# A change to a kernel

A Trainium2 kernel in Tile for eight cores. Each change is traced through the code before it is run; then its result is given, and at the end why.

## The reference

~~~python
import numpy as np
import jax
import jax.numpy as jnp
def _softmax(x, axis=-1):
    return jax.nn.softmax(x, axis=axis)
def _gelu(x):
    return jax.nn.gelu(x, approximate=True)
def _silu(x):
    return jax.nn.silu(x)
def _sigmoid(x):
    return jax.nn.sigmoid(x)
def _layernorm(x, axis=-1, eps=1e-05):
    m = jnp.mean(x, axis=axis, keepdims=True)
    v = jnp.var(x, axis=axis, keepdims=True)
    return (x - m) / jnp.sqrt(v + eps)
def _scatter_add(tgt, idx, src, axis=0):
    return tgt.at[idx].add(src)
def _segment_sum(src, seg, n):
    return jax.ops.segment_sum(src, seg, n)
kernel_name = 'mk_adaln_d1_jaxref_r4_593f93'
def setup_float32(seed: int=0):
    np.random.seed(seed)
    _w = jnp.asarray
    def _L0_attn_setup():
        import jax, jax.numpy as jnp
        import numpy as np
        HID = 512
        HEADS = 16
        HD = HID // HEADS
        EPS = 1e-06
        def _heads(x, b, s):
            return x.reshape(b, s, HEADS, HD).transpose(0, 2, 1, 3)
        key = jax.random.key(0)
        ks = jax.random.split(key, 9)
        s = 1.0 / np.sqrt(HID)
        return {'hidden_states': jax.random.normal(ks[0], (4, 1024, HID), jnp.float32), 'q_w': jax.random.normal(ks[1], (HID, HID), jnp.float32) * s, 'q_b': jnp.zeros((HID,), jnp.float32), 'k_w': jax.random.normal(ks[2], (HID, HID), jnp.float32) * s, 'k_b': jnp.zeros((HID,), jnp.float32), 'v_w': jax.random.normal(ks[3], (HID, HID), jnp.float32) * s, 'v_b': jnp.zeros((HID,), jnp.float32), 'o_w': jax.random.normal(ks[4], (HID, HID), jnp.float32) * s, 'o_b': jnp.zeros((HID,), jnp.float32)}
    _L0_attn_in = _L0_attn_setup()
    def _L0_ffn_setup():
        import jax, jax.numpy as jnp
        import numpy as np
        B, S, D, H = (4, 512, 512, 2048)
        def fwht(x):
            orig_shape = x.shape
            n = orig_shape[-1]
            x = x.reshape(-1, n)
            h = 1
            while h < n:
                xb = x.reshape(-1, n // (2 * h), 2, h)
                a = xb[:, :, 0, :]
                b = xb[:, :, 1, :]
                x = jnp.stack([a + b, a - b], axis=2).reshape(-1, n)
                h *= 2
            scale = jnp.asarray(1.0 / np.sqrt(n), dtype=x.dtype)
            return (x * scale).reshape(orig_shape)
        key = jax.random.key(0)
        kx, k1, k2, k3 = jax.random.split(key, 4)
        x = jax.random.normal(kx, (B, S, D), dtype=jnp.float32)
        W1 = jax.random.normal(k1, (H, D), dtype=jnp.float32) * (1.0 / np.sqrt(D))
        W2 = jax.random.normal(k2, (D, H), dtype=jnp.float32) * (1.0 / np.sqrt(H))
        W3 = jax.random.normal(k3, (H, D), dtype=jnp.float32) * (1.0 / np.sqrt(D))
        return {'x': x, 'W1': W1, 'W2': W2, 'W3': W3}
    _L0_ffn_in = _L0_ffn_setup()
    _L0_c = _w((lambda *s: np.random.randn(*s).astype(np.float32) * 0.05)(4, 512))
    _L0_wmod = _w((lambda *s: np.random.randn(*s).astype(np.float32) * 0.05)(512, 6 * 512) * 512 ** (-0.5))
    _d = {'L0_attn_hidden_states': _L0_attn_in['hidden_states'], 'L0_attn_q_w': _L0_attn_in['q_w'], 'L0_attn_q_b': _L0_attn_in['q_b'], 'L0_attn_k_w': _L0_attn_in['k_w'], 'L0_attn_k_b': _L0_attn_in['k_b'], 'L0_attn_v_w': _L0_attn_in['v_w'], 'L0_attn_v_b': _L0_attn_in['v_b'], 'L0_attn_o_w': _L0_attn_in['o_w'], 'L0_attn_o_b': _L0_attn_in['o_b'], 'L0_ffn_W1': _L0_ffn_in['W1'], 'L0_ffn_W2': _L0_ffn_in['W2'], 'L0_ffn_W3': _L0_ffn_in['W3'], 'L0_c': _L0_c, 'L0_wmod': _L0_wmod}
    _x0 = _d['L0_attn_hidden_states']
    _d['L0_attn_hidden_states'] = jax.random.normal(jax.random.fold_in(jax.random.key(0), 1), (4, 512, 512), dtype=_x0.dtype)
    del _x0
    return _d
def reference_float32(L0_attn_hidden_states, L0_attn_q_w, L0_attn_q_b, L0_attn_k_w, L0_attn_k_b, L0_attn_v_w, L0_attn_v_b, L0_attn_o_w, L0_attn_o_b, L0_ffn_W1, L0_ffn_W2, L0_ffn_W3, L0_c, L0_wmod):
    def _L0_attn_ref(hidden_states, q_w, q_b, k_w, k_b, v_w, v_b, o_w, o_b):
        import jax, jax.numpy as jnp
        import numpy as np
        HID = 512
        HEADS = 16
        HD = HID // HEADS
        EPS = 1e-06
        def _heads(x, b, s):
            return x.reshape(b, s, HEADS, HD).transpose(0, 2, 1, 3)
        b, s, _ = hidden_states.shape
        q = _heads(hidden_states @ q_w.T + q_b, b, s)
        k = _heads(hidden_states @ k_w.T + k_b, b, s)
        v = _heads(hidden_states @ v_w.T + v_b, b, s)
        qp = jax.nn.elu(q) + 1.0
        kp = jax.nn.elu(k) + 1.0
        kv = jnp.einsum('bhsd,bhse->bhde', kp, v)
        z = jnp.einsum('bhsd,bhd->bhs', qp, kp.sum(axis=2))[..., None]
        attn = jnp.einsum('bhsd,bhde->bhse', qp, kv) / (z + EPS)
        out = attn.transpose(0, 2, 1, 3).reshape(b, s, HID)
        return out @ o_w.T + o_b
    def _L0_ffn_ref(x, W1, W2, W3):
        import jax, jax.numpy as jnp
        import numpy as np
        B, S, D, H = (4, 512, 512, 2048)
        def fwht(x):
            orig_shape = x.shape
            n = orig_shape[-1]
            x = x.reshape(-1, n)
            h = 1
            while h < n:
                xb = x.reshape(-1, n // (2 * h), 2, h)
                a = xb[:, :, 0, :]
                b = xb[:, :, 1, :]
                x = jnp.stack([a + b, a - b], axis=2).reshape(-1, n)
                h *= 2
            scale = jnp.asarray(1.0 / np.sqrt(n), dtype=x.dtype)
            return (x * scale).reshape(orig_shape)
        up_gate = jnp.einsum('bsd,hd->bsh', x, W1)
        up_lin = jnp.einsum('bsd,hd->bsh', x, W3)
        hidden = jax.nn.silu(up_gate) * up_lin
        hidden = fwht(hidden)
        out = jnp.einsum('bsh,dh->bsd', hidden, W2)
        return out
    x = L0_attn_hidden_states
    mod = (_silu(L0_c) @ L0_wmod).reshape(L0_c.shape[0], 6, 1, -1)
    sa, ca, ga, sb, cb, gb = (mod[:, 0], mod[:, 1], mod[:, 2], mod[:, 3], mod[:, 4], mod[:, 5])
    ga = (2 * (ga >= 0) - 1) * jnp.maximum(jnp.abs(ga), 0.25)
    gb = (2 * (gb >= 0) - 1) * jnp.maximum(jnp.abs(gb), 0.25)
    h = _layernorm(x, axis=-1) * (1 + ca) + sa
    x = x + ga * _L0_attn_ref(h, L0_attn_q_w, L0_attn_q_b, L0_attn_k_w, L0_attn_k_b, L0_attn_v_w, L0_attn_v_b, L0_attn_o_w, L0_attn_o_b)
    h = _layernorm(x, axis=-1) * (1 + cb) + sb
    x = x + gb * _L0_ffn_ref(h, L0_ffn_W1, L0_ffn_W2, L0_ffn_W3)
    return x
_drawn_inputs = setup_float32
def setup_float32(seed=0):
    import zlib
    import numpy as np
    out = dict(_drawn_inputs(seed))
    spreads = {'L0_attn_q_b': (0.0, 0.8),
     'L0_attn_k_b': (0.0, 0.8),
     'L0_attn_v_b': (0.0, 0.326),
     'L0_attn_o_b': (0.0, 0.308)}
    factors = {'L0_attn_q_w': 8.0, 'L0_attn_k_w': 8.0, 'L0_attn_v_w': 5.037}
    for name, (base, spread) in spreads.items():
        noise = np.random.default_rng([zlib.crc32(name.encode()), seed]).standard_normal(out[name].shape)
        drawn = base * np.exp(spread * noise) if base else spread * noise
        out[name] = jnp.asarray(drawn.astype(out[name].dtype))
    for name, factor in factors.items():
        out[name] = (out[name] * factor).astype(out[name].dtype)
    return out
def setup_inputs():
    return {k: jnp.asarray(v).astype(jnp.bfloat16) for k, v in setup_float32(0).items()}
def reference(**inputs):
    out = reference_float32(**{k: v.astype(jnp.float32) for k, v in inputs.items()})
    return jax.tree.map(lambda v: v.astype(jnp.bfloat16), out)
~~~

## The kernel

This version passes the check below.

~~~python
import ml_dtypes
import numpy as np
import concourse.bass as bass
import concourse.tile as tile
from concourse import mybir
from concourse.libnrt import PhysicalAddress, get_dma_mask_from_physical, logical_to_physical_core_id
BF = mybir.dt.bfloat16
F32 = mybir.dt.float32
ACTF = mybir.ActivationFunctionType
OP = mybir.AluOpType
P = 128
ET = mybir.EngineType
ALL = ("core_a", "core_b", "hbm")
def input_shard_spec():
    return {
        "L0_attn_hidden_states": (("core_a", "core_b"), "hbm", None),
        "L0_attn_q_w": (ALL, None),
        "L0_attn_k_w": (ALL, None),
        "L0_attn_v_w": (ALL, None),
        "L0_attn_o_w": (ALL, None),
        "L0_ffn_W1": (ALL, None),
        "L0_ffn_W2": (ALL, None),
        "L0_ffn_W3": (ALL, None),
        "L0_wmod": (None, ALL),
    }
def _hadamard(n):
    h = np.ones((1, 1))
    while h.shape[0] < n:
        h = np.block([[h, h], [h, -h]])
    return h
def _consts():
    c = np.zeros((P, 3 * P), np.float32)
    c[:, 0:P] = np.eye(P)
    c[:, P : 2 * P] = np.kron(np.eye(8), _hadamard(16))
    c[:, 2 * P : 3 * P] = _hadamard(P)
    return c.astype(ml_dtypes.bfloat16)
def kernel(tc: tile.TileContext, ins: dict, outs: list) -> None:
    nc = tc.nc
    with tc.manual_schedule(engines={ET.PE, ET.Activation, ET.DVE, ET.Pool, ET.SP}):
        _body(tc, nc, ins, outs)
def _rank_phys(arm, rank):
    return logical_to_physical_core_id(arm.logical - arm.logical % 8 + rank, arm.node_id_4)
def _route(src, dst, node):
    pa = PhysicalAddress.from_phys(dst, node_id=node)
    return {"pid": pa.pnc, "routing_id": pa.rid, "dma_engine_mask": get_dma_mask_from_physical(src, dst)}
def _body(tc, nc, ins, outs):
    out = outs[0]
    x_in = ins["L0_attn_hidden_states"][:, :, :].flatten_outer_dims()
    cst_d = nc.inline_tensor(_consts(), name="cst")
    groups = [list(range(8))]
    V, S, PE = nc.vector, nc.scalar, nc.tensor
    def after(inst, dep):
        tc.add_manual_dep(
            inst.ins,
            dep.ins.name,
            mybir.DependencyInfo(mybir.DependencyClass.Sync, mybir.DependencyReason.DATA),
            reason="late load",
        )
    with tc.sbuf_pool(name="sb", bufs=1) as sb, tc.psum_pool(name="ps", bufs=1) as ps:
        def T(shape, dt, name):
            return sb.tile(shape, dt, name=name)
        def tp(shape):
            return ps.tile(shape, BF, name="mm", tag="mm", bufs=5)
        def mm(shape):
            return ps.tile(shape, F32, name="mm", tag="mm", bufs=5)
        def res(shape):
            return ps.tile(shape, F32, name="res", tag="res", bufs=3)
        identt = T([P, P], BF, "identt")
        cst = T([P, 2 * P], BF, "cst")
        wk = T([64, 512], BF, "wk")
        wv = T([64, 512], BF, "wv")
        wq = T([64, 512], BF, "wq")
        wo = T([64, 512], BF, "wo")
        w1 = T([P, 2, 512], BF, "w1")
        w3 = T([P, 2, 512], BF, "w3")
        w2 = T([P, 8, P], BF, "w2")
        wm = T([P, 4, 384], BF, "wm")
        xt = T([P, 2, 512], BF, "xt")
        ct = T([4, 512], BF, "ct")
        qb4 = T([4, P], BF, "qb4")
        kbz = T([P, 512], BF, "kbz")
        obz = T([P, 512], BF, "obz")
        vbz = T([P, 512], BF, "vbz")
        tiny = T([1, 2], F32, "tiny")
        bd_r = T([P, 4, 4, 33], BF, "bd_r")
        warm = T([P, 512], BF, "warm")
        V.memset(tiny[:], 0.0)
        V.memset(bd_r[:], 0.0)
        V.memset(warm[:], 0.0)
        V.memset(kbz[:], 0.0)
        V.memset(vbz[:], 0.0)
        V.memset(obz[:], 0.0)
        nc.sync.dma_start(out=identt[:], in_=cst_d[:, 0:P])
        S.dma_start(out=ct[:], in_=ins["L0_c"][:, :])
        nc.gpsimd.dma_start(out=wk[:], in_=ins["L0_attn_k_w"][:, :])
        nc.gpsimd.dma_start(out=wm[:], in_=ins["L0_wmod"][:, :].rearrange("(k p) c -> p k c", p=P))
        nc.sync.dma_start(out=xt[:, 0, :], in_=x_in[0:P, :])
        nc.sync.dma_start(out=xt[:, 1, :], in_=x_in[P : 2 * P, :])
        nc.sync.dma_start(out=wv[:], in_=ins["L0_attn_v_w"][:, :])
        nc.sync.dma_start(out=kbz[0:1, :], in_=ins["L0_attn_k_b"][:].rearrange("(k p) -> k p", k=1))
        nc.sync.dma_start(out=qb4[:], in_=ins["L0_attn_q_b"][:].rearrange("(k p) -> k p", p=P))
        nc.sync.dma_start(out=wq[:], in_=ins["L0_attn_q_w"][:, :])
        nc.sync.dma_start(out=wo[:], in_=ins["L0_attn_o_w"][:, :])
        nc.sync.dma_start(out=vbz[0:1, :], in_=ins["L0_attn_v_b"][:].rearrange("(k p) -> k p", k=1))
        nc.sync.dma_start(out=obz[0:1, :], in_=ins["L0_attn_o_b"][:].rearrange("(k p) -> k p", k=1))
        ident = identt[:]
        bdh = cst[:, 0:P]
        h128 = cst[:, P : 2 * P]
        sel = T([P, P], BF, "sel")
        V.memset(sel[:], 0.0)
        V.memset(sel[0:1, :], 1.0)
        nhalf = T([P, 2], F32, "nhalf")
        V.memset(nhalf[:], -0.5)
        vaug = T([P, 2, 16, 33], BF, "vaug")
        V.memset(vaug[:, :, :, 32:33], 1.0)
        bd_l = T([P, 4, 4, 33], BF, "bd_l")
        V.memset(bd_l[:], 0.0)
        S.activation(tiny[:, 1:2], tiny[:, 0:1], ACTF.Silu)
        batch = V.snap(V.partition_id() // 2)
        wkT_l = T([P, 4, 64], BF, "wkT_l")
        wvT_l = T([P, 4, 64], BF, "wvT_l")
        wqT_l = T([P, 4, 64], BF, "wqT_l")
        woT_l = T([P, 4, 64], BF, "woT_l")
        w13T_l = [[T([P, 4, P], BF, f"w13T_l{a}{w}") for w in range(2)] for a in range(2)]
        w2T_l = T([P, 16, 64], BF, "w2T_l")
        mod_l = T([P, 3, 4], F32, "mod_l")
        ych = [(0, 0, 256), (0, 256, 512), (1, 0, 256), (1, 256, 512)]
        y_l = [T([P, hi - lo], BF, f"y_l{c}") for c, (t, lo, hi) in enumerate(ych)]
        wkT = T([P, 8, 4, 64], BF, "wkT")
        wvT = T([P, 8, 4, 64], BF, "wvT")
        wqT = T([P, 4, 8, 64], BF, "wqT")
        woT = T([P, 8, 4, 64], BF, "woT")
        w13T = [[T([P, 8, 4, P], BF, f"w13T{a}{w}") for w in range(2)] for a in range(2)]
        w2T = T([P, 8, 16, 64], BF, "w2T")
        mod_g = T([P, 8, 3, 4], F32, "mod_g")
        y_g = [T([P, 8, hi - lo], BF, f"y_g{c}") for c, (t, lo, hi) in enumerate(ych)]
        with tc.collective(
            replica_groups=groups,
            shared_outs=[t[:] for t in (wkT, wvT, wqT, woT, *w13T[0], *w13T[1], w2T, mod_g, bd_r, *y_g)],
            sems=15,
        ) as cc:
            sems = iter(cc.sems)
            def gather(dst, src, pat):
                s = next(sems)
                inc = cc.remote_dma_broadcast_einops(dst[:], src, remote_sem=s, repeat=pat)
                cc.wait_inc(s, inc, acquire=[dst[:]])
            def copy(eng, dst, src):
                return (V.tensor_copy if eng == 0 else S.copy)(dst, src)
            def prep4(nat, rows, dst, eng):
                pt = tp([P, 4, rows])
                for i in range(4):
                    PE.transpose(pt[:, i, :], nat[:, i * P : (i + 1) * P], ident[0:rows, 0:rows])
                src = pt[:] if len(dst.shape) == 3 else pt[:].rearrange("p a (w c) -> p w a c", w=2)
                return copy(eng, dst, src)
            def prep_tr(nat):
                pt = tp([P, 4, P])
                for i in range(4):
                    PE.transpose(pt[:, i, :], nat[:, i * P : (i + 1) * P], ident)
                return pt
            def fill(n):
                pf = mm([P, 512])
                for _ in range(n):
                    PE.matmul(pf[:], warm[:, 0:P], warm[:], start=True, stop=True)
            fill(4)
            ksem = next(sems)
            def k_gather(p0):
                return cc.remote_dma_broadcast_einops(wkT[p0 : p0 + 64], wkT_l[p0 : p0 + 64], remote_sem=ksem, repeat="R p a b -> S p R a b")
            st1 = T([P, 2, 6], F32, "st1")
            mv1 = T([P, 2, 2], F32, "mv1")
            rs1 = T([P, 2], F32, "rs1")
            n1 = T([P, 2, 512], BF, "n1")
            def ln_stat(src, t, st, mv, rs):
                V.bn_stats(st[:, t, :], src)
                V.bn_aggr(mv[:, t, :], st[:, t, :])
                V.tensor_scalar(rs[:, t : t + 1], mv[:, t, 1:2], 1e-5, None, OP.add)
                nc.gpsimd.tensor_tensor(rs[:, t : t + 1], rs[:, t : t + 1], nhalf[:, t : t + 1], OP.pow)
            def ln_apply(src, dst, t, mv, rs):
                return V.tensor_scalar(dst[:, t, :], src, mv[:, t, 0:1], rs[:, t : t + 1], OP.subtract, OP.mult)
            sc = T([4, 512], BF, "sc")
            S.activation(sc[:], ct[:], ACTF.Silu)
            S.activation(tiny[:, 1:2], tiny[:, 0:1], ACTF.Exp)
            scT = T([P, 4, 4], BF, "scT")
            pt = tp([P, 4, 4])
            for k in range(4):
                PE.transpose(pt[:, k, :], sc[:, k * P : (k + 1) * P], ident[0:4, 0:4])
            copy(0, scT[:], pt[:])
            prep4(wk, 64, wkT_l[:], 0)
            kinc = k_gather(0)
            fill(2)
            ln_stat(xt[:, 0, :], 0, st1, mv1, rs1)
            pm = mm([P, 3, 4])
            for j in range(3):
                for k in range(4):
                    PE.matmul(pm[:, j, :], wm[:, k, j * P : (j + 1) * P], scT[:, k, :], start=(k == 0), stop=(k == 3))
            copy(1, mod_l[:], pm[:])
            gather(mod_g, mod_l[:], "R p a b -> S p R a b")
            kinc += k_gather(64)
            cc.wait_inc(ksem, kinc, acquire=[wkT[:]])
            prep4(wv, 64, wvT_l[:], 1)
            prep4(wq, 64, wqT_l[:], 1)
            pks = [res([P, 512]) for _ in range(2)]
            for t in range(2):
                PE.matmul(pks[t][:], sel[:], kbz[:], start=True, stop=False)
            ln_stat(xt[:, 1, :], 1, st1, mv1, rs1)
            gather(wvT, wvT_l[:], "R p a b -> S p R a b")
            ln_apply(xt[:, 0, :], n1, 0, mv1, rs1)
            ln_apply(xt[:, 1, :], n1, 1, mv1, rs1)
            gather(wqT, wqT_l[:], "R p a c -> S p a R c")
            mod = T([P, 24], F32, "mod")
            mg = mod_g[:].rearrange("p r j b -> p (r j) b")
            V.tensor_copy(mod[:], mg[:, :, bass.ds(batch, 1)].rearrange("p a b -> p (a b)"))
            modv = mod[:].rearrange("p (c i) -> p c i", c=6)
            sc1 = T([P, 2, 4], F32, "sc1")
            V.tensor_scalar(sc1[:], modv[:, 1:5:3, :], 1.0, None, OP.add)
            def hT_tr(n_, t, nv):
                pts = [tp([P, nv, P]), tp([P, 4 - nv, P])]
                for i in range(4):
                    b_ = i >= nv
                    PE.transpose(pts[b_][:, i - b_ * nv, :], n_[:, t, i * P : (i + 1) * P], ident)
                return [pts[i >= nv][:, i - (i >= nv) * nv, :] for i in range(4)]
            def hT_ev(src, t, nv):
                last = None
                for i in range(4):
                    s, b = sc1[:, 0, i : i + 1], modv[:, 0, i : i + 1]
                    o = hT[:, i, t * P : (t + 1) * P]
                    if i >= nv:
                        last = S.activation(o, src[i], ACTF.Identity, bias=b, scale=s)
                    else:
                        V.tensor_scalar(o, src[i], s, b, OP.mult, OP.add)
                return last
            hT = T([P, 4, 256], BF, "hT")
            h0 = hT_tr(n1, 0, 2)
            fill(1)
            h1 = hT_tr(n1, 1, 3)
            hT_ev(h0, 0, 2)
            hT_ev(h1, 1, 3)
            fill(1)
            prep4(wo, 64, woT_l[:], 0)
            gather(woT, woT_l[:], "R p a c -> S p R a c")
            pt = tp([P, 4])
            PE.transpose(pt[:], qb4[:], ident[0:4, 0:4])
            gsel = T([P, 2, 4], F32, "gsel")
            gabs = T([P, 2, 4], F32, "gabs")
            gcol = T([P, 2, 4], BF, "gcol")
            gm = modv[:, 2:6:3, :]
            V.tensor_scalar(gsel[:], gm, 0.0, 0.5, OP.is_ge, OP.subtract)
            V.scalar_tensor_tensor(gabs[:], gm, -1.0, gm, OP.mult, OP.max)
            V.tensor_scalar(gabs[:], gabs[:], 0.25, 2.0, OP.max, OP.mult)
            V.tensor_tensor(gcol[:], gsel[:], gabs[:], OP.mult)
            qbc = T([P, 3, 4], F32, "qbc")
            V.tensor_scalar(qbc[:, 0, :], pt[:], -1.0, None, OP.mult)
            V.tensor_scalar(qbc[:, 1, :], pt[:], 1.0, None, OP.add)
            V.tensor_copy(qbc[:, 2, :], pt[:])
            gbc = [T([P, 512], BF if n == 0 else F32, f"gbc{n}") for n in range(3)]
            def gate_mm(n, alloc=mm):
                pg = alloc([P, 512])
                for i in range(4):
                    PE.matmul(pg[:, i * P : (i + 1) * P], gcol[:, n, i : i + 1].to_broadcast([P, P]), ident, start=True, stop=True)
                return pg
            kp = T([P, 2, 512], BF, "kp")
            ke = T([P, 2, 512], BF, "ke")
            pv = [mm([P, 512])]
            pqs = {}
            qpT = T([P, 4, 256], BF, "qpT")
            qe = T([P, 4, 256], BF, "qe")
            gob = T([P, 512], BF, "gob")
            wos = T([P, 4, 8, 64], BF, "wos")
            v16 = "p (h e) -> p h e"
            def k_mm(t):
                for i in range(4):
                    PE.matmul(pks[t][:], hT[:, i, t * P : (t + 1) * P], wkT[:, :, i, :], start=False, stop=(i == 3))
            def k_relu(t):
                return S.activation(ke[:, t, :], pks[t][:], ACTF.Relu, scale=-1.0)
            def k_exp(t):
                S.activation(ke[:, t, :], ke[:, t, :], ACTF.Exp, scale=-1.0)
            def k_max(t):
                V.scalar_tensor_tensor(kp[:, t, :], pks[t][:], 1.0, ke[:, t, :], OP.add, OP.max)
            def q_mm(m):
                pq = pqs[m] = mm([P, 256])
                for i in range(4):
                    PE.matmul(pq[:], wqT[:, i, 2 * m : 2 * m + 2, :].rearrange("p r c -> p (r c)"), hT[:, i, :], start=(i == 0), stop=(i == 3))
            def q_relu(m):
                S.activation(qe[:, m, :], pqs[m][:], ACTF.Relu, bias=qbc[:, 0, m : m + 1], scale=-1.0)
            def q_exp(m):
                S.activation(qe[:, m, :], qe[:, m, :], ACTF.Exp, scale=-1.0)
            def q_max(m):
                V.scalar_tensor_tensor(qpT[:, m, :], pqs[m][:], qbc[:, 1, m : m + 1], qe[:, m, :], OP.add, OP.max)
            def wos_scale(i):
                nc.gpsimd.tensor_tensor(wos[:, i], woT[:, :, i, :], gbc[0][:].rearrange("p (r c) -> p r c", c=64), OP.mult)
            def w13_gather(a, w):
                gather(w13T[a][w], w13T_l[a][w][:], "R p a b -> S p R a b")
            k_mm(0)
            late = k_relu(0)
            k_exp(0)
            for dst, src in (
                (w1[:], ins["L0_ffn_W1"][:, :].rearrange("(a p) i -> p a i", p=P)),
                (w3[:], ins["L0_ffn_W3"][:, :].rearrange("(a p) i -> p a i", p=P)),
                (cst[:], cst_d[:, P : 3 * P]),
                (w2[:], ins["L0_ffn_W2"][:, :].flatten().rearrange("(g p f) -> p g f", p=P, f=P)),
            ):
                after(nc.sync.dma_start(out=dst, in_=src), late)
            k_mm(1)
            k_relu(1)
            k_exp(1)
            PE.matmul(pv[0][:], sel[:], vbz[:], start=True, stop=False)
            pg = gate_mm(0, res)
            for i in range(4):
                PE.matmul(pv[0][:], hT[:, i, 0:P], wvT[:, :, i, :], start=False, stop=(i == 3))
            S.copy(vaug[:, 0, :, 0:32], pv[0][:].rearrange(v16, e=32))
            k_max(0)
            V.tensor_copy(gbc[0][:], pg[:])
            k_max(1)
            q_mm(0)
            q_relu(0)
            q_exp(0)
            wos_scale(0)
            wos_scale(1)
            for h in range(2):
                hs = slice(256 * h, 256 * h + 256)
                pvh = mm([P, 256])
                PE.matmul(pvh[:], sel[:], vbz[:, hs], start=True, stop=False)
                for i in range(4):
                    PE.matmul(pvh[:], hT[:, i, P : 2 * P], wvT[:, 4 * h : 4 * h + 4, i, :], start=False, stop=(i == 3))
                copy(h, vaug[:, 1, 8 * h : 8 * h + 8, 0:32], pvh[:].rearrange(v16, e=32))
            q_max(0)
            V.tensor_tensor(gob[:], gbc[0][:], obz[:], OP.mult)
            q_mm(1)
            q_relu(1)
            pkv = [res([P, 2, 132]) for _ in range(2)]
            for g in range(4):
                for t in range(2):
                    PE.matmul(pkv[g // 2][:, g % 2, :], kp[:, t, g * P : (g + 1) * P], vaug[:, t, 4 * g : 4 * g + 4, :], start=(t == 0), stop=(t == 1))
            for j in range(4):
                sl = slice(32 * j, 32 * j + 32)
                for hf in range(2):
                    copy(hf, bd_l[sl, j, 2 * hf : 2 * hf + 2, :], pkv[hf][sl, :, 33 * j : 33 * j + 33])
            kvsem = next(sems)
            for arm in tc.SwitchCoreId([ET.Pool], n=256):
                rank = arm.logical % 8
                rt = _route(_rank_phys(arm, rank), _rank_phys(arm, rank ^ 1), arm.node_id_4)
                for j in range(4):
                    sl = slice(32 * j, 32 * j + 32)
                    cc.remote_dma(bd_r[sl, j], bd_l[sl, j], remote_sem=kvsem, **rt)
                cc.wait_inc(kvsem, 4 * rt["dma_engine_mask"].bit_count(), acquire=[bd_r[:]])
            q_mm(2)
            q_mm(3)
            pw1 = prep_tr(w1[:, 0, :])
            V.tensor_scalar(qe[:, 2, :], pqs[2][:], qbc[:, 2, 2:3], 0.0, OP.add, OP.min)
            q_exp(1)
            S.activation(qe[:, 2, :], qe[:, 2, :], ACTF.Exp)
            q_relu(3)
            q_exp(3)
            q_max(1)
            q_max(2)
            wos_scale(2)
            wos_scale(3)
            po0 = [res([P, 256]) for _ in range(2)]
            po1 = res([P, 512])
            halves = [(slice(256 * h, 256 * h + 256), slice(4 * h, 4 * h + 4)) for h in range(2)]
            S.copy(w13T_l[0][0][:], pw1[:])
            w13_gather(0, 0)
            S.activation(tiny[:, 1:2], tiny[:, 0:1], ACTF.Sqrt)
            at = T([P, 2, 512], BF, "at")
            atT = T([P, 4, 256], BF, "atT")
            zr = T([P, 2, 16], F32, "zr")
            pas = {}
            def attn_mm(t, hf):
                pa = pas[t, hf] = mm([P, 8, 33])
                for g in range(2):
                    gg = 2 * hf + g
                    for b, bd in enumerate((bd_l, bd_r)):
                        PE.matmul(pa[:, 4 * g : 4 * g + 4, :], qpT[:, gg, t * P : (t + 1) * P], bd[:, :, gg, :], start=(b == 0), stop=(b == 1))
            def z_of(t, hf):
                return zr[:, t, 8 * hf : 8 * hf + 8]
            def z_recip(hf):
                for t in range(2):
                    V.tensor_scalar(z_of(t, hf), pas[t, hf][:, :, 32], 1e-6, None, OP.add)
                for t in range(2):
                    V.reciprocal(z_of(t, hf), z_of(t, hf))
            def at_mul(t, hf):
                V.tensor_tensor(
                    at[:, t, 256 * hf : 256 * hf + 256].rearrange("p (h e) -> p h e", e=32),
                    pas[t, hf][:, :, 0:32],
                    z_of(t, hf).unsqueeze(2).to_broadcast([P, 8, 32]),
                    OP.mult,
                )
            def res_mm(t, h=None):
                p, dsl = (po1, slice(0, 512)) if t == 1 else (po0[h], halves[h][0])
                PE.matmul(p[:], ident, xt[:, t, dsl], start=True, stop=False)
                PE.matmul(p[:], sel[:], gob[:, dsl], start=False, stop=False)
            attn_mm(0, 0)
            attn_mm(1, 0)
            z_recip(0)
            q_max(3)
            res_mm(0, 0)
            res_mm(0, 1)
            attn_mm(0, 1)
            attn_mm(1, 1)
            at_mul(0, 0)
            at_mul(1, 0)
            z_recip(1)
            at_mul(0, 1)
            at_mul(1, 1)
            def u_mm(c):
                pu_ = mm([P, 512])
                for g in range(4):
                    PE.matmul(pu_[:, g * P : (g + 1) * P], w2[:, 4 * c + g, :], bdh, start=True, stop=True)
                return pu_
            def at_tr(pt, t, rng):
                for i in rng:
                    PE.transpose(pt[:, i, :], at[:, t, i * P : (i + 1) * P], ident)
            def at_ev(pt, t):
                S.copy(atT[:, :, t * P : (t + 1) * P], pt[:])
            u = T([P, 1024], BF, "u")
            def u_copy(c, src):
                S.copy(u[:, 512 * c : 512 * c + 512], src[:])
            u_copy(0, u_mm(0))
            pt = tp([P, 4, P])
            at_tr(pt, 0, range(2))
            p11 = prep_tr(w3[:, 1, :])
            V.tensor_copy(w13T_l[1][1][:], p11[:])
            at_tr(pt, 0, range(2, 4))
            at_ev(pt, 0)
            prep4(w3[:, 0, :], P, w13T_l[0][1][:], 0)
            p10 = prep_tr(w1[:, 1, :])
            pt = tp([P, 4, P])
            at_tr(pt, 1, range(4))
            at_ev(pt, 1)
            w13_gather(0, 1)
            V.tensor_copy(w13T_l[1][0][:], p10[:])
            w13_gather(1, 0)
            w13_gather(1, 1)
            for h, (dsl, rsl) in enumerate(halves):
                for i in range(4):
                    PE.matmul(po0[h][:], atT[:, i, 0:P], wos[:, i, rsl, :], start=False, stop=(i == 3))
            pu1 = u_mm(1)
            res_mm(1)
            for i in range(4):
                PE.matmul(po1[:], atT[:, i, P : 2 * P], wos[:, i], start=False, stop=(i == 3))
            pg = gate_mm(1)
            n2 = T([P, 2, 512], BF, "n2")
            st2 = T([P, 2, 2, 6], F32, "st2")
            mv2 = T([P, 2, 2], F32, "mv2")
            rs2 = T([P, 2], F32, "rs2")
            nm2 = T([P, 2], F32, "nm2")
            h2T = T([P, 4, 256], BF, "h2T")
            x2g = T([P, 2, 512], BF, "x2g")
            epsc = T([P, 1], F32, "epsc")
            nc.gpsimd.memset(epsc[:], 1e-5)
            def std2(t):
                S.activation(rs2[:, t : t + 1], mv2[:, t, 1:2], ACTF.Sqrt, bias=epsc[:])
            def w2_mul(c):
                S.mul(w2T_l[:].rearrange("p h d -> p d h")[:, 32 * c : 32 * c + 32, :], pws[c][:], 2048.0 ** -0.5)
            def negmr(t):
                V.scalar_tensor_tensor(nm2[:, t : t + 1], mv2[:, t, 0:1], -1.0, rs2[:, t : t + 1], OP.mult, OP.mult)
            def h2_tr(t, nv):
                pts = [tp([P, n, P]) for n in (nv, 4 - nv) if n]
                for i in range(4):
                    b_ = i >= nv
                    PE.transpose(pts[b_][:, i - b_ * nv, :], n2[:, t, i * P : (i + 1) * P], ident)
                return [pts[i >= nv][:, i - (i >= nv) * nv, :] for i in range(4)]
            def h2_ev(src, t, i, eng):
                s, b = sc1[:, 1, i : i + 1], modv[:, 3, i : i + 1]
                o = h2T[:, i, t * P : (t + 1) * P]
                if eng:
                    S.activation(o, src[i], ACTF.Identity, bias=b, scale=s)
                else:
                    V.tensor_scalar(o, src[i], s, b, OP.mult, OP.add)
            for h in range(2):
                V.bn_stats(st2[:, 0, h, :], po0[h][:])
            V.bn_aggr(mv2[:, 0, :], st2[:, 0])
            std2(0)
            u_copy(1, pu1)
            V.reciprocal(rs2[:, 0:1], rs2[:, 0:1])
            negmr(0)
            V.tensor_scalar(n2[:, 0, 0:256], po0[0][:], mv2[:, 0, 0:1], rs2[:, 0:1], OP.subtract, OP.mult)
            S.activation(n2[:, 0, 256:512], po0[1][:], ACTF.Identity, bias=nm2[:, 0:1], scale=rs2[:, 0:1])
            S.copy(gbc[1][:], pg[:])
            V.bn_stats(st2[:, 1, 0, :], po1[:])
            V.bn_aggr(mv2[:, 1, :], st2[:, 1, 0, :])
            h0 = h2_tr(0, 2)
            pws = [mm([P, 32, 16]) for _ in range(2)]
            for c in range(2):
                PE.matmul(pws[c][:], h128, u[:, 512 * c : 512 * c + 512], start=True, stop=True)
            std2(1)
            for i in range(4):
                h2_ev(h0, 0, i, i // 2)
            V.reciprocal(rs2[:, 1:2], rs2[:, 1:2])
            V.tensor_scalar(n2[:, 1, :], po1[:], mv2[:, 1, 0:1], rs2[:, 1:2], OP.subtract, OP.mult)
            w2_mul(0)
            w2_mul(1)
            gather(w2T, w2T_l[:], "R p a b -> S p R a b")
            S.activation(tiny[:, 1:2], tiny[:, 0:1], ACTF.Silu)
            hid = T([P, 16, 256], BF, "hid")
            sl_ = [T([P, 256], BF, f"silu{i}") for i in range(3)]
            order = [(a, r) for a in range(2) for r in range(8)]
            def up_mm(pu, a, r, sl):
                for w in range(2):
                    for i in range(4):
                        PE.matmul(pu[:, w, sl], w13T[a][w][:, r, i, :], h2T[:, i, sl], start=(i == 0), stop=(i == 3))
            head = []
            for n in range(4):
                if n == 2:
                    h1 = h2_tr(1, 4)
                    for i in range(4):
                        h2_ev(h1, 1, i, 0)
                head.append(mm([P, 2, 256]))
                up_mm(head[n], *order[n], slice(0, P))
            for n in range(4):
                up_mm(head[n], *order[n], slice(P, 2 * P))
            for n, (a, r) in enumerate(order):
                j = 2 * r + a
                if n < 4:
                    pu = head[n]
                else:
                    pu = mm([P, 2, 256])
                    up_mm(pu, a, r, slice(0, 256))
                s = sl_[n % 3]
                S.activation(s[:], pu[:, 0, :], ACTF.Silu)
                V.tensor_tensor(hid[:, j, :], s[:], pu[:, 1, :], OP.mult)
                if n < 8:
                    ps_ = slice(64 * n, 64 * n + 64)
                    V.reciprocal(gbc[2][:, ps_], gbc[1][:, ps_])
                if n in (8, 9):
                    ds_ = halves[n - 8][0]
                    V.tensor_tensor(x2g[:, 0, ds_], po0[n - 8][:], gbc[2][:, ds_], OP.mult)
                if n == 10:
                    V.tensor_tensor(x2g[:, 1, :], po1[:], gbc[2][:], OP.mult)
            for c, (t, lo, hi) in enumerate(ych):
                acc = res([P, hi - lo])
                PE.matmul(acc[:], ident, x2g[:, t, lo:hi], start=True, stop=False)
                for n, (a, r) in enumerate(order):
                    j = 2 * r + a
                    PE.matmul(acc[:], hid[:, j, t * P : (t + 1) * P], w2T[:, lo // 64 : hi // 64, j, :], start=False, stop=(n == 15))
                V.tensor_tensor(y_l[c][:], acc[:], gbc[1][:, lo:hi], OP.mult)
            ysems = [next(sems) for _ in ych]
            for arm in tc.SwitchCoreId([ET.Pool], n=256):
                rank = arm.logical % 8
                src, dst = _rank_phys(arm, rank), _rank_phys(arm, 0)
                for c in range(len(ych)):
                    cc.remote_dma(y_g[c][:, rank, :], y_l[c][:], remote_sem=ysems[c], **_route(src, dst, arm.node_id_4))
                if rank == 0:
                    inc = sum(_route(_rank_phys(arm, r), dst, arm.node_id_4)["dma_engine_mask"].bit_count() for r in range(8))
                    for c in range(len(ych)):
                        cc.wait_inc(ysems[c], inc, acquire=[y_g[c][:]])
        ov = out[:, :, :].flatten_outer_dims().rearrange("(r t p) d -> t p r d", t=2, p=P)
        with tc.If(nc.sync.partition_id() == 0):
          for c, (t, lo, hi) in enumerate(ych):
            nc.sync.dma_start(out=ov[t][:, :, lo:hi], in_=y_g[c][:])
~~~

## The check

Each version is built for the chip and then run in the instruction-level simulator with its race detector on. The run must end, and the outputs must be finite and agree with the reference within bounds. A version can fail by a data race, a semaphore race, a deadlock, NaN or inf, wrong values, a read of memory that it has not written, or a refusal by the build. The simulator fills memory that was never written with NaN and refuses most reads of bytes that still belong to an earlier tile. Tile gives a tile its slot at its first write; tiles of one tag take their slots in the order in which the code first writes them, while other ready work may be reordered; a deadlock over slots is found when the kernel is built. The race detector takes semaphore waits and drains, with what follows from them, as order. Queue order serves between TensorE's matmuls and transposes, except in the row-tile case below; on another engine it does not order a compute instruction's write after an earlier compute instruction's read, whatever the distance. It also counts as data races, when nothing orders them, two engines on one PSUM bank and 32-partition quadrant, reads included; two matmuls from different row tiles of one tiling mode into one bank and quadrant; and two Pool instructions in which different Q7 cores both read or both write the same 16 partitions, the cores being counted from each operand's start partition. A wait on an engine's compute instruction covers its earlier compute instructions. Most reads of SBUF or PSUM bytes last written under another tensor's name are refused, padding included.

## Change 1, to the kernel above

~~~diff
--- before.py
+++ after.py
@@ -247,10 +247,9 @@
             V.scalar_tensor_tensor(gabs[:], gm, -1.0, gm, OP.mult, OP.max)
             V.tensor_scalar(gabs[:], gabs[:], 0.25, 2.0, OP.max, OP.mult)
             V.tensor_tensor(gcol[:], gsel[:], gabs[:], OP.mult)
-            qbc = T([P, 3, 4], F32, "qbc")
-            V.tensor_scalar(qbc[:, 0, :], pt[:], -1.0, None, OP.mult)
+            qbc = T([P, 2, 4], F32, "qbc")
             V.tensor_scalar(qbc[:, 1, :], pt[:], 1.0, None, OP.add)
-            V.tensor_copy(qbc[:, 2, :], pt[:])
+            V.tensor_copy(qbc[:, 0, :], pt[:])
             gbc = [T([P, 512], BF if n == 0 else F32, f"gbc{n}") for n in range(3)]
             def gate_mm(n, alloc=mm):
                 pg = alloc([P, 512])
@@ -259,7 +258,6 @@
                 return pg
             kp = T([P, 2, 512], BF, "kp")
             ke = T([P, 2, 512], BF, "ke")
-            pv = [mm([P, 512])]
             pqs = {}
             qpT = T([P, 4, 256], BF, "qpT")
             qe = T([P, 4, 256], BF, "qe")
@@ -269,29 +267,26 @@
             def k_mm(t):
                 for i in range(4):
                     PE.matmul(pks[t][:], hT[:, i, t * P : (t + 1) * P], wkT[:, :, i, :], start=False, stop=(i == 3))
-            def k_relu(t):
-                return S.activation(ke[:, t, :], pks[t][:], ACTF.Relu, scale=-1.0)
             def k_exp(t):
-                S.activation(ke[:, t, :], ke[:, t, :], ACTF.Exp, scale=-1.0)
+                return S.activation(ke[:, t, :], pks[t][:], ACTF.Exp)
             def k_max(t):
+                V.tensor_scalar(ke[:, t, :], ke[:, t, :], 1.0, None, OP.min)
                 V.scalar_tensor_tensor(kp[:, t, :], pks[t][:], 1.0, ke[:, t, :], OP.add, OP.max)
             def q_mm(m):
                 pq = pqs[m] = mm([P, 256])
                 for i in range(4):
                     PE.matmul(pq[:], wqT[:, i, 2 * m : 2 * m + 2, :].rearrange("p r c -> p (r c)"), hT[:, i, :], start=(i == 0), stop=(i == 3))
-            def q_relu(m):
-                S.activation(qe[:, m, :], pqs[m][:], ACTF.Relu, bias=qbc[:, 0, m : m + 1], scale=-1.0)
             def q_exp(m):
-                S.activation(qe[:, m, :], qe[:, m, :], ACTF.Exp, scale=-1.0)
+                S.activation(qe[:, m, :], pqs[m][:], ACTF.Exp, bias=qbc[:, 0, m : m + 1])
             def q_max(m):
+                V.tensor_scalar(qe[:, m, :], qe[:, m, :], 1.0, None, OP.min)
                 V.scalar_tensor_tensor(qpT[:, m, :], pqs[m][:], qbc[:, 1, m : m + 1], qe[:, m, :], OP.add, OP.max)
             def wos_scale(i):
                 nc.gpsimd.tensor_tensor(wos[:, i], woT[:, :, i, :], gbc[0][:].rearrange("p (r c) -> p r c", c=64), OP.mult)
             def w13_gather(a, w):
                 gather(w13T[a][w], w13T_l[a][w][:], "R p a b -> S p R a b")
             k_mm(0)
-            late = k_relu(0)
-            k_exp(0)
+            late = k_exp(0)
             for dst, src in (
                 (w1[:], ins["L0_ffn_W1"][:, :].rearrange("(a p) i -> p a i", p=P)),
                 (w3[:], ins["L0_ffn_W3"][:, :].rearrange("(a p) i -> p a i", p=P)),
@@ -300,20 +295,20 @@
             ):
                 after(nc.sync.dma_start(out=dst, in_=src), late)
             k_mm(1)
-            k_relu(1)
             k_exp(1)
-            PE.matmul(pv[0][:], sel[:], vbz[:], start=True, stop=False)
+            k_max(0)
+            pv0 = mm([P, 512])
+            PE.matmul(pv0[:], sel[:], vbz[:], start=True, stop=False)
             pg = gate_mm(0, res)
             for i in range(4):
-                PE.matmul(pv[0][:], hT[:, i, 0:P], wvT[:, :, i, :], start=False, stop=(i == 3))
-            S.copy(vaug[:, 0, :, 0:32], pv[0][:].rearrange(v16, e=32))
-            k_max(0)
-            V.tensor_copy(gbc[0][:], pg[:])
+                PE.matmul(pv0[:], hT[:, i, 0:P], wvT[:, :, i, :], start=False, stop=(i == 3))
+            S.copy(gbc[0][:], pg[:])
+            S.copy(vaug[:, 0, :, 0:32], pv0[:].rearrange(v16, e=32))
             k_max(1)
+            wos_scale(0)
+            V.tensor_tensor(gob[:], gbc[0][:], obz[:], OP.mult)
             q_mm(0)
-            q_relu(0)
             q_exp(0)
-            wos_scale(0)
             wos_scale(1)
             for h in range(2):
                 hs = slice(256 * h, 256 * h + 256)
@@ -321,11 +316,12 @@
                 PE.matmul(pvh[:], sel[:], vbz[:, hs], start=True, stop=False)
                 for i in range(4):
                     PE.matmul(pvh[:], hT[:, i, P : 2 * P], wvT[:, 4 * h : 4 * h + 4, i, :], start=False, stop=(i == 3))
-                copy(h, vaug[:, 1, 8 * h : 8 * h + 8, 0:32], pvh[:].rearrange(v16, e=32))
+                S.copy(vaug[:, 1, 8 * h : 8 * h + 8, 0:32], pvh[:].rearrange(v16, e=32))
             q_max(0)
-            V.tensor_tensor(gob[:], gbc[0][:], obz[:], OP.mult)
+            pw1 = prep_tr(w1[:, 0, :])
+            V.tensor_copy(w13T_l[0][0][:], pw1[:])
             q_mm(1)
-            q_relu(1)
+            q_exp(1)
             pkv = [res([P, 2, 132]) for _ in range(2)]
             for g in range(4):
                 for t in range(2):
@@ -342,24 +338,19 @@
                     sl = slice(32 * j, 32 * j + 32)
                     cc.remote_dma(bd_r[sl, j], bd_l[sl, j], remote_sem=kvsem, **rt)
                 cc.wait_inc(kvsem, 4 * rt["dma_engine_mask"].bit_count(), acquire=[bd_r[:]])
+            w13_gather(0, 0)
+            wos_scale(2)
+            wos_scale(3)
             q_mm(2)
             q_mm(3)
-            pw1 = prep_tr(w1[:, 0, :])
-            V.tensor_scalar(qe[:, 2, :], pqs[2][:], qbc[:, 2, 2:3], 0.0, OP.add, OP.min)
-            q_exp(1)
-            S.activation(qe[:, 2, :], qe[:, 2, :], ACTF.Exp)
-            q_relu(3)
+            q_max(1)
+            q_exp(2)
+            q_max(2)
             q_exp(3)
-            q_max(1)
-            q_max(2)
-            wos_scale(2)
-            wos_scale(3)
+            S.activation(tiny[:, 1:2], tiny[:, 0:1], ACTF.Sqrt)
             po0 = [res([P, 256]) for _ in range(2)]
             po1 = res([P, 512])
             halves = [(slice(256 * h, 256 * h + 256), slice(4 * h, 4 * h + 4)) for h in range(2)]
-            S.copy(w13T_l[0][0][:], pw1[:])
-            w13_gather(0, 0)
-            S.activation(tiny[:, 1:2], tiny[:, 0:1], ACTF.Sqrt)
             at = T([P, 2, 512], BF, "at")
             atT = T([P, 4, 256], BF, "atT")
             zr = T([P, 2, 16], F32, "zr")
@@ -390,10 +381,13 @@
                 PE.matmul(p[:], sel[:], gob[:, dsl], start=False, stop=False)
             attn_mm(0, 0)
             attn_mm(1, 0)
+            q_max(3)
             z_recip(0)
-            q_max(3)
             res_mm(0, 0)
             res_mm(0, 1)
+            pw3 = prep_tr(w3[:, 0, :])
+            S.copy(w13T_l[0][1][:], pw3[:])
+            w13_gather(0, 1)
             attn_mm(0, 1)
             attn_mm(1, 1)
             at_mul(0, 0)
@@ -409,32 +403,34 @@
             def at_tr(pt, t, rng):
                 for i in rng:
                     PE.transpose(pt[:, i, :], at[:, t, i * P : (i + 1) * P], ident)
-            def at_ev(pt, t):
-                S.copy(atT[:, :, t * P : (t + 1) * P], pt[:])
+            def at_ev(pt, t, lo, hi):
+                S.copy(atT[:, lo:hi, t * P : (t + 1) * P], pt[:, lo:hi, :])
+            def o_mm0(rng):
+                for h, (dsl, rsl) in enumerate(halves):
+                    for i in rng:
+                        PE.matmul(po0[h][:], atT[:, i, 0:P], wos[:, i, rsl, :], start=False, stop=(i == 3))
             u = T([P, 1024], BF, "u")
             def u_copy(c, src):
                 S.copy(u[:, 512 * c : 512 * c + 512], src[:])
-            u_copy(0, u_mm(0))
-            pt = tp([P, 4, P])
-            at_tr(pt, 0, range(2))
+            pu0 = u_mm(0)
+            pt0 = tp([P, 4, P])
+            at_tr(pt0, 0, range(2))
+            at_ev(pt0, 0, 0, 2)
             p11 = prep_tr(w3[:, 1, :])
+            PE.matmul(po1[:], ident, xt[:, 1, :], start=True, stop=False)
+            pt0b = tp([P, 4, P])
+            at_tr(pt0b, 0, range(2, 4))
+            at_ev(pt0b, 0, 2, 4)
             V.tensor_copy(w13T_l[1][1][:], p11[:])
-            at_tr(pt, 0, range(2, 4))
-            at_ev(pt, 0)
-            prep4(w3[:, 0, :], P, w13T_l[0][1][:], 0)
-            p10 = prep_tr(w1[:, 1, :])
-            pt = tp([P, 4, P])
-            at_tr(pt, 1, range(4))
-            at_ev(pt, 1)
-            w13_gather(0, 1)
-            V.tensor_copy(w13T_l[1][0][:], p10[:])
-            w13_gather(1, 0)
             w13_gather(1, 1)
-            for h, (dsl, rsl) in enumerate(halves):
-                for i in range(4):
-                    PE.matmul(po0[h][:], atT[:, i, 0:P], wos[:, i, rsl, :], start=False, stop=(i == 3))
+            o_mm0(range(2))
+            pt1 = tp([P, 4, P])
+            at_tr(pt1, 1, range(4))
+            at_ev(pt1, 1, 0, 4)
+            o_mm0(range(2, 4))
+            u_copy(0, pu0)
             pu1 = u_mm(1)
-            res_mm(1)
+            PE.matmul(po1[:], sel[:], gob[:], start=False, stop=False)
             for i in range(4):
                 PE.matmul(po1[:], atT[:, i, P : 2 * P], wos[:, i], start=False, stop=(i == 3))
             pg = gate_mm(1)
@@ -477,18 +473,21 @@
             S.activation(n2[:, 0, 256:512], po0[1][:], ACTF.Identity, bias=nm2[:, 0:1], scale=rs2[:, 0:1])
             S.copy(gbc[1][:], pg[:])
             V.bn_stats(st2[:, 1, 0, :], po1[:])
-            V.bn_aggr(mv2[:, 1, :], st2[:, 1, 0, :])
             h0 = h2_tr(0, 2)
             pws = [mm([P, 32, 16]) for _ in range(2)]
             for c in range(2):
                 PE.matmul(pws[c][:], h128, u[:, 512 * c : 512 * c + 512], start=True, stop=True)
-            std2(1)
             for i in range(4):
                 h2_ev(h0, 0, i, i // 2)
+            V.bn_aggr(mv2[:, 1, :], st2[:, 1, 0, :])
+            std2(1)
             V.reciprocal(rs2[:, 1:2], rs2[:, 1:2])
             V.tensor_scalar(n2[:, 1, :], po1[:], mv2[:, 1, 0:1], rs2[:, 1:2], OP.subtract, OP.mult)
             w2_mul(0)
             w2_mul(1)
+            p10 = prep_tr(w1[:, 1, :])
+            S.copy(w13T_l[1][0][:], p10[:])
+            w13_gather(1, 0)
             gather(w2T, w2T_l[:], "R p a b -> S p R a b")
             S.activation(tiny[:, 1:2], tiny[:, 0:1], ACTF.Silu)
             hid = T([P, 16, 256], BF, "hid")
@@ -500,7 +499,7 @@
                         PE.matmul(pu[:, w, sl], w13T[a][w][:, r, i, :], h2T[:, i, sl], start=(i == 0), stop=(i == 3))
             head = []
             for n in range(4):
-                if n == 2:
+                if n == 3:
                     h1 = h2_tr(1, 4)
                     for i in range(4):
                         h2_ev(h1, 1, i, 0)
~~~

### Trace

1. Hunks in order.
   - `qbc` shrinks to [P, 2, 4]; slot 0 becomes +q_b.
   - The `pv` list goes; `pv0 = mm(...)` appears later.
   - `k_relu` and `q_relu` go. Exp reads PSUM directly, and a DVE `min` with 1.0 is added to `k_max` and `q_max`.
   - `late` becomes `k_exp(0)`.
   - `gbc[0]` and both halves of `vaug[:, 1]` are copied on ScalarE.
   - `pw1` and `q_exp(1)` move up; `w13_gather(0, 0)`, `wos_scale(2)`, `wos_scale(3)` and the Sqrt warm-up move.
   - `q_max(3)` goes before `z_recip(0)`. `pw3` and `w13_gather(0, 1)` move before `attn_mm(0, 1)`.
   - `at_ev` is split by range, `o_mm0` is split, and the `po1` seed is split in two.
   - `bn_aggr`/`std2(1)` move down; `p10` and `w13_gather(1, 0)` move after `w2_mul`.
   - The `h2_tr(1, 4)` trip moves from n == 2 to n == 3.

2. Algebra of the new elu. The target is elu(x)+1: x+1 for x > 0, exp(x) otherwise. The new form is max(x+1, min(exp(x), 1)). At x = 3 it gives max(4, 1) = 4; at x = -2 it gives max(-1, 0.135) = 0.135; at x = 0 both give 1. For q, the exponent is pq + `qbc[:, 0]` = q, and the max uses `qbc[:, 1]` = q_b + 1. The two agree. No reader of `qbc[:, 2]` is left: the old `V.tensor_scalar(qe[:, 2, :], ...)` is removed.

3. Can the unclamped Exp overflow? The weights have spread 8/sqrt(512) and the normalised input has norm near sqrt(512), so q and k have spread about 8 with bias 0.8. About a million samples of each reach near 5 sigma, 40 to 45. exp(45) is about 3.5e19, against a bf16 limit near e^88. Reaching inf would need 11 sigma. The clamp then yields 1.0, and the `max` picks x+1. No inf is expected.

4. Do ScalarE and VectorE meet on a `pks` or `pq` bank? `S.activation(ke[:, t, :], pks[t][:], ACTF.Exp)` reads the bank. In `k_max` the first DVE instruction reads `ke`, so it waits for that Exp; the following `scalar_tensor_tensor` reads `pks[t]` after it on the same queue and itself reads the clamped `ke`. The Exp is thus complete before DVE touches the bank. The `q_max` chain has the same shape through `qe`. The in-place `min` followed by a read of the same bytes is a DVE read-after-write, for which the Trainium skill on the Vector engine demands a semaphore; Tile tracks that dependency from the access patterns.

5. Slots of tag `res`, three buffers. First writes run: pks0, pks1, pg, pkv0, pkv1, po0[0], po0[1], po1.
   - pkv0 and pkv1 need `k_max(0)` and `k_max(1)`, both emitted earlier.
   - po0[0] needs pg freed by `S.copy(gbc[0][:], pg[:])`.
   - po0[1] and po1 need the `bd_l` copies.
   - po1 is now first written by the `ident` matmul after `p11`, still after both po0 tiles. The acc tiles follow the x2g reads. No cycle.

6. Slots of tag `mm`, five buffers, each tile matched with the fifth before it:
   - pv0 follows h1a, whose readers are in `hT_ev`; pq0, pvh0, pvh1 and pw1 follow h1b, fill, the wo tile and the qb4 tile, all last used earlier.
   - pq1 after pv0 (vaug copy), pq2 after pq0 (`q_max(0)`), pq3 after pvh0, pas00 after pvh1, pas10 after pw1 (`V.tensor_copy`).
   - pw3 after pq1 (`q_max(1)`), pas01 after pq2 (`q_max(2)`), pas11 after pq3 (`q_max(3)`, now emitted just after `attn_mm(1, 0)`).
   - pu0 after pas00 and pt0 after pas10 (`at_mul`), p11 after pw3, pt0b after pas01, pt1 after pas11.

7. Continued: pu1 is matched with pu0, read by `u_copy(0, pu0)`, which stands before `u_mm(1)`. On ScalarE that copy sits behind `at_ev(pt1, 1, 0, 4)`, whose transposes precede pu1 on TensorE, so it is not circular. The gate tile follows pt0, h0a p11, h0b pt0b, pws0 pt1, pws1 pu1 (`u_copy(1, pu1)`). p10 follows the gate tile, freed by `S.copy(gbc[1][:], pg[:])`.

8. Head of the up projection: head0 takes h0a, head1 h0b, head2 pws0 (`w2_mul(0)`), the h1 tile pws1 (`w2_mul(1)`), head3 p10 (`S.copy`). That makes five live at most: four heads and h1. Then n = 4 is matched with head0, freed by the Silu and the `hid` multiply. Second halves of head0 to head3 read `h2T[:, i, 128:256]`, written by `h2_ev(h1, 1, i, 0)`; these are emitted at n = 3, before that loop. Last trip n = 15 follows the usual rotation. No deadlock.

9. Accumulation groups. Does splitting the `po1` seed disturb `has_written`? The `ident` matmul has start=True over the whole bank; the `sel` matmul and four output matmuls have start=False, the last with stop. Between them TensorE writes only other banks. `o_mm0(range(2))` and `o_mm0(range(2, 4))` both keep start=False on po0, seeded by `res_mm(0, 0)` and `res_mm(0, 1)`; stop comes only at i = 3. The skill on PSUM says clearing is per bank and quadrant, and no other start lands there.

10. The split transposes. `at_tr(pt0, 0, range(2))` writes pt0[:, 0:2] and `at_ev(pt0, 0, 0, 2)` reads exactly those. pt0b is written at 2:4 and read at 2:4; its unwritten half is never read. Together they fill atT[:, 0:4, 0:128]; `at_ev(pt1, 1, 0, 4)` fills 128:256. Every later read is written.

11. Pool and cross-core order. If `wait_inc` blocks Pool, the order is wos 0 and 1, kv exchange, gather (0,0), wos 2 and 3, gather (0,1), gather (1,1), the `epsc` memset, gather (1,0), w2T. Each gather's source precedes it: `pw1` on DVE, `pw3` on ScalarE, `p11` on DVE, none needing a later Pool instruction. `p10` is copied after `std2`, which needs `epsc`, and its gather comes after `epsc`. All cores use the same order. Semaphores used: ksem, four early gathers, kvsem, four w13, w2, four y, total 15 = `sems=15`.

12. Remaining places. `late` is returned by `k_exp`, so `late.ins` exists. `w1` is read by `prep_tr` after its load; that load needs only `k_exp(0)`. `gob` is written before `res_mm`. `wos_scale` operands are SBUF, legal on Pool. The Sqrt warm-up follows the last Exp. `bn_aggr` and `std2(1)` still precede the reciprocal; ScalarE reaches `std2(1)` after its two `h2_ev` calls, which depend only on n2[0].

13. Weighing: no fault was met. The riskiest new access is Exp straight from PSUM with DVE reading the same bank; the `ke`/`qe` dependency inside `k_max`/`q_max` closes it. The tightest resource is the `mm` ring around p10 and head3, closed by `S.copy(gbc[1][:], pg[:])` and `S.copy(w13T_l[1][0][:], p10[:])`. The forecast is a pass.

Verdict before the run: it passes the check (chance of passing: 88 in 100).

### Result

The version produced NaN or inf.

~~~text
concourse.bass_interp.WorkerFailure: Worker process crashed during simulation: 1 (exit code 1), 2 (exit code 1)
Worker 1 raised bass_rust.NonfiniteError: dt.float32@mm_351_set:[[256, 128], [1, 256]]_acted has 128 nonfinite elements, 0.390625%
(The other workers' errors are in this exception's `raised`, and on stderr.)
~~~

## Trying a fix

Worker 1's float32 tensor has 128 partitions of 256 elements; 128 of its 32768 values are nonfinite. That fits a `pqs[m]` tile under the new `ACTF.Exp` in `q_exp`. Likely `fold_in(key(0), 1)` equals `ks[1]`, the key of `q_w`, so batch 0 of the input repeats the unscaled `q_w`. A token times its own weight row is then about 8/sqrt(512) * 512 = 181, one value per partition for 128 tokens, far beyond fp32's exp limit near 88.7. Step 3 assumed independence. The old Relu kept the exponent at or below 0; `OP.min` with 1.0 comes after the overflow. The repair has to clamp before Exp. VectorE can do so in place of its later `min`, keeping one ScalarE pass. `k_exp` has the same slip, though its values may stay finite.

~~~diff
--- before.py
+++ after.py
@@ -269,7 +269,7 @@
                     PE.matmul(pks[t][:], hT[:, i, t * P : (t + 1) * P], wkT[:, :, i, :], start=False, stop=(i == 3))
             def k_exp(t):
-                return S.activation(ke[:, t, :], pks[t][:], ACTF.Exp)
+                V.tensor_scalar(ke[:, t, :], pks[t][:], 0.0, None, OP.min)
+                return S.activation(ke[:, t, :], ke[:, t, :], ACTF.Exp)
             def k_max(t):
-                V.tensor_scalar(ke[:, t, :], ke[:, t, :], 1.0, None, OP.min)
                 V.scalar_tensor_tensor(kp[:, t, :], pks[t][:], 1.0, ke[:, t, :], OP.add, OP.max)
             def q_mm(m):
@@ -278,7 +278,7 @@
                     PE.matmul(pq[:], wqT[:, i, 2 * m : 2 * m + 2, :].rearrange("p r c -> p (r c)"), hT[:, i, :], start=(i == 0), stop=(i == 3))
             def q_exp(m):
-                S.activation(qe[:, m, :], pqs[m][:], ACTF.Exp, bias=qbc[:, 0, m : m + 1])
+                V.tensor_scalar(qe[:, m, :], pqs[m][:], qbc[:, 0, m : m + 1], 0.0, OP.add, OP.min)
+                S.activation(qe[:, m, :], qe[:, m, :], ACTF.Exp)
             def q_max(m):
-                V.tensor_scalar(qe[:, m, :], qe[:, m, :], 1.0, None, OP.min)
                 V.scalar_tensor_tensor(qpT[:, m, :], pqs[m][:], qbc[:, 1, m : m + 1], qe[:, m, :], OP.add, OP.max)
             def wos_scale(i):
~~~

Every exponent is now at most 0, so Exp lies between 0 and 1 and the final `max` still gives elu + 1. Rounding the clamped exponent to bf16 matches the passing kernel. Only VectorE reads the `pks` and `pqs` banks, and `k_max` and `q_max` remain their last readers, so slot order is unchanged. Each moved `min` waits only for matmuls written earlier. The remaining risk is a fault in the later reordering that the first run never reached. Chance of passing: 88 in 100.

The patched version passed the check.

The run confirms that clamping before Exp removes the non-finite values; the patched version was not run on a chip. It cures the fault and gives up Exp's direct PSUM read: each Exp now follows a VectorE `min`. ScalarE's `Relu` was another place. The `k_exp` hunk was not tested alone. "The old Relu" misses m = 2, which used `OP.min`; "waits only for matmuls" omits `qbc`, read by q's `min`.

## Why change 1 failed

The deciding rule is the check's, that a version fails by NaN or inf; the message shows it applied to an instruction's result and not only to the outputs. Before the change, `k_relu` and `q_relu`, and `OP.min` with 0.0 for m = 2, kept Exp's argument from being positive.

The code masks the inf: the min yields 1.0 and `OP.max` takes q + 1. No chip run is shown. On a chip the output would be unharmed as far as the code shows, and only the checker objects.

The trace in hindsight. Step 3 went wrong. It asked the right question but took the input and the weights as independent, and concluded "Reaching inf would need 11 sigma". The draws were never compared, though the printed setup shows both coming from `jax.random.key(0)`: index 1 of `jax.random.split(key, 9)` for `q_w`, and `fold_in(..., 1)` for the replaced hidden states. That the two keys are equal is inferred: the run bears out the overflow in Exp, not where the large values come from. Step 2 is right that the final values of the two forms agree, but that says nothing of the intermediate, which rested on step 3 alone. Step 13 then ranked bank ordering as the riskiest access, when it was Exp's range. The patched version keeps the rest of the reordering and passes.

To carry over. When a clamp moves from before an Exp to after it, bound the Exp's argument from the actual input draws, checking for shared random keys between activations and weights, because the check refuses inf even where a later min hides it.
